# A change to a kernel

A Trainium2 kernel in raw Bass. Each change is traced through the code before it is run; then its result is given, and at the end why.

## The inputs

The reference program's inputs, by name, type and shape:

~~~text
x: float32 [16, 128, 256]
ctx_2048: float32 [16, 128, 256]
g_xattn: float32 [1]
g_ffn: float32 [1]
L0_xattn_Wq: float32 [512, 256]
L0_xattn_Wk: float32 [256, 64]
L0_xattn_Wv: float32 [256, 64]
L0_xattn_Wsk: float32 [256, 64]
L0_xattn_Wsv: float32 [256, 64]
L0_xattn_Wo: float32 [256, 256]
L0_ffn_Wq: float32 [256, 512]
L0_ffn_keys: float32 [4, 128, 2, 64]
L0_ffn_e_down: float32 [2048, 256]
L0_ffn_e_up: float32 [2048, 256]
~~~

## The kernel

This version passes the check below.

~~~python
from contextlib import ExitStack
import numpy as np
import concourse.bass as bass
from concourse import mybir
F32 = mybir.dt.float32
BF16 = mybir.dt.bfloat16
U32 = mybir.dt.uint32
ALU = mybir.AluOpType
ACT = mybir.ActivationFunctionType
AX_X = mybir.AxisListType.X
B, T, HID = 16, 128, 256
KC = HID // 128
NH, NKV, D = 32, 8, 8
NP = NH // 2
W_SSM, W_ATT = 64, 32
QB = 64
K1, K2, K3 = 128, 128, 96
KALL = K1 + K2 + K3
A3_LO = T - K3
Q_PART = [0, 0, 0, 1, 1, 2]
K_PART = [0, 1, 2, 0, 1, 0]
R_QK = len(Q_PART) * D
R_ALIBI, N_ALIBI = R_QK, 3
R_MASK = R_ALIBI + N_ALIBI
R_MAX, N_MAX = R_MASK + QB, 2
ROWS = R_MAX + N_MAX
MASKED = -1e30
FH, FK, DK, NK, E = 4, 8, 64, 128, 2048
NI1 = E // NK
NPICK = FH * FK
NG = T // 4
EPS = 1e-5
STORES = 5 * 16
QK_DMAS = len(Q_PART) * 2 * 16
M_DMAS = N_MAX * 16
NFILL = 12
def program(nc, x, ctx_t, g, wq, wk, wv, wsk, wsv, wo, fwq, keys_t, down_t, up,
            c_ident, c_krows, c_qrows, c_iota2, c_iota1, c_ranks, out):
    st = ExitStack()
    with st:
        def sb(name, shape, dt=F32):
            return st.enter_context(nc.sbuf_tensor(name, shape, dt))
        def ps(name):
            return st.enter_context(nc.psum_tensor(name, [128, 512], F32))
        def sem(name):
            return st.enter_context(nc.semaphore(name))
        wq_sb = sb("wq_sb", [128, 2 * KC, HID])
        wk_sb = sb("wk_sb", [128, 2, KC, NKV * D])
        wv_sb = sb("wv_sb", [128, 2, KC, NKV * D])
        wo_sb = sb("wo_sb", [128, 2, HID])
        fwq_sb = sb("fwq_sb", [128, KC, 2 * FH * DK])
        keys_sb = sb("keys_sb", [128, FH, NK])
        down_sb = sb("down_sb", [128, KC, E])
        up_sb = sb("up_sb", [128, NI1, HID])
        ident = sb("ident", [128, 128])
        iota2 = sb("iota2", [128, NK, NG], BF16)
        iota1 = sb("iota1", [128, 4, NI1, NG], BF16)
        ranks = sb("ranks", [128, FK])
        gates = sb("gates", [128, 2])
        half_neg = sb("half_neg", [128, 1])
        x_in = sb("x_in", [128, HID])
        x_res = sb("x_res", [128, HID])
        ctx_sb = sb("ctx_sb", [128, KC, T])
        stats = sb("stats", [128, 6])
        mv = sb("mv", [128, 2])
        var_eps = sb("var_eps", [128, 1])
        rstd = sb("rstd", [128, 1])
        xn = sb("xn", [128, HID])
        xn_t = sb("xn_t", [128, KC, T])
        qk_parts = sb("qk_parts", [128, 3, 3 * T], BF16)
        qk_rest = sb("qk_rest", [128, 3 * T])
        q_op = sb("q_op", [ROWS, NP, 2, 2 * QB], BF16)
        k_op = sb("k_op", [ROWS, NKV, KALL], BF16)
        v_sb = sb("v_sb", [128, 3, NKV, D + 1])
        m_neg = sb("m_neg", [128, NP, 2])
        mt_parts = sb("mt_parts", [2 * NP, N_MAX, 128], BF16)
        probs = sb("probs", [128, 2, 3, 512])
        rden = sb("rden", [128, 2 * NP])
        o_norm = sb("o_norm", [128, 2 * NP, D])
        o_t = sb("o_t", [128, 2, T])
        x2 = sb("x2", [128, HID])
        stats2 = sb("stats2", [128, 6])
        mv2 = sb("mv2", [128, 2])
        var_eps2 = sb("var_eps2", [128, 1])
        rstd2 = sb("rstd2", [128, 1])
        xn2 = sb("xn2", [128, HID])
        xn2_t = sb("xn2_t", [128, KC, T])
        fq_t = sb("fq_t", [128, FH, T])
        sims = sb("sims", [128, 2, FH, NK])
        top_s = sb("top_s", [128, 2, FH, FK])
        top_i = sb("top_i", [128, 2, FH, FK], U32)
        top_if = sb("top_if", [128, 2 * FH, FK])
        pair_s = sb("pair_s", [128, FH, FK, FK])
        fin_s = sb("fin_s", [128, FH, FK])
        fin_i = sb("fin_i", [128, NPICK], U32)
        rank12 = sb("rank12", [128, 2, NPICK], U32)
        hot_r = sb("hot_r", [128, 2 * NPICK, FK])
        val_r = sb("val_r", [128, 2 * NPICK, FK])
        pick_i = sb("pick_i", [128, 2, NPICK])
        beyond = sb("beyond", [128, NPICK])
        picks = sb("picks", [128, 3, NPICK])
        picks_t = sb("picks_t", [128, 3, NG])
        ib = sb("ib", [128, 2, NG], BF16)
        w_parts = sb("w_parts", [128, 3, NG], BF16)
        w_rest = sb("w_rest", [128, NG])
        hot2 = sb("hot2", [128, NK, NG], BF16)
        hot1 = sb("hot1", [128, 4 * NI1, NG], BF16)
        w_hot1 = sb("w_hot1", [128, 3, 4 * NI1, NG], BF16)
        th = sb("th", [128, 2, 512])
        hs = sb("hs", [128, NI1, T])
        act_t = sb("act_t", [128, NI1, T])
        y = sb("y", [128, HID])
        q_scratch = nc.dram_tensor("q_scratch", (3, D, NP, 2 * T), BF16, kind="Internal").ap()
        k_scratch = nc.dram_tensor("k_scratch", (3, D, NKV, KALL), BF16, kind="Internal").ap()
        score_ps = [ps("score_ps0"), ps("score_ps1")]
        o_ps = ps("o_ps")
        att_ps = ps("att_ps")
        h_ps = [ps("h_ps0"), ps("h_ps1")]
        c_ps = ps("c_ps")
        ffn_ps = ps("ffn_ps")
        coef_ps = [c_ps, h_ps[0], h_ps[1], c_ps]
        att_w_loaded = sem("att_w_loaded")
        ffn_w_loaded = sem("ffn_w_loaded")
        up_loaded = sem("up_loaded")
        x_loaded = sem("x_loaded")
        ctx_loaded = sem("ctx_loaded")
        res_loaded = sem("res_loaded")
        parts_stored = sem("parts_stored")
        operands_loaded = sem("operands_loaded")
        max_loaded = sem("max_loaded")
        out_stored = sem("out_stored")
        setup_done = sem("setup_done")
        wq_scaled = sem("wq_scaled")
        gates_ready = sem("gates_ready")
        var_ready = sem("var_ready")
        rstd_ready = sem("rstd_ready")
        xn_ready = sem("xn_ready")
        xn_transposed = sem("xn_transposed")
        xn_t_ready = sem("xn_t_ready")
        qk_projected = sem("qk_projected")
        v_projected = sem("v_projected")
        v_ready = sem("v_ready")
        first_v_ready = sem("first_v_ready")
        hi_ready = sem("hi_ready")
        rest_ready = sem("rest_ready")
        mid_ready = sem("mid_ready")
        parts_ready = sem("parts_ready")
        max_filled = sem("max_filled")
        max_taken = sem("max_taken")
        max_transposed = sem("max_transposed")
        max_split = sem("max_split")
        scores_filled = sem("scores_filled")
        exp_done = sem("exp_done")
        pv_done = sem("pv_done")
        o_normed = sem("o_normed")
        o_transposed = sem("o_transposed")
        o_t_ready = sem("o_t_ready")
        wo_done = sem("wo_done")
        x2_ready = sem("x2_ready")
        var2_ready = sem("var2_ready")
        rstd2_ready = sem("rstd2_ready")
        xn2_ready = sem("xn2_ready")
        xn2_transposed = sem("xn2_transposed")
        xn2_t_ready = sem("xn2_t_ready")
        fq_projected = sem("fq_projected")
        fq_t_ready = sem("fq_t_ready")
        sims_filled = sem("sims_filled")
        sims_ready = sem("sims_ready")
        hot2_ready = sem("hot2_ready")
        hot1_ready = sem("hot1_ready")
        h_filled = sem("h_filled")
        tanh_done = sem("tanh_done")
        hs_ready = sem("hs_ready")
        coef_filled = sem("coef_filled")
        act_ready = sem("act_ready")
        up_done = sem("up_done")
        y_ready = sem("y_ready")
        dve_step = sem("dve_step")
        block = st.enter_context(nc.Block())
        @block.sync
        def _(sp):
            def load(dst, src, s):
                sp.dma_start(dst, src).then_inc(s, 16)
            load(x_in[:, :], x[0, :, :], x_loaded)
            load(ctx_sb[:, :, :], ctx_t[0, :, :, :], ctx_loaded)
            load(ident[:, :], c_ident[:, :], att_w_loaded)
            load(wq_sb[:, :, :], wq.rearrange("(k p) n -> p k n", p=128), att_w_loaded)
            for a, (kk, vv) in enumerate(((wsk, wsv), (wk, wv))):
                load(wk_sb[:, a], kk.rearrange("(k p) n -> p k n", p=128), att_w_loaded)
                load(wv_sb[:, a], vv.rearrange("(k p) n -> p k n", p=128), att_w_loaded)
            load(k_op[R_ALIBI:ROWS, :, :], c_krows[:, :, :], att_w_loaded)
            load(q_op[R_ALIBI:R_MAX, :, :, :], c_qrows[:, :, :, :], att_w_loaded)
            load(wo_sb[:, :, :], wo[:, :, :], att_w_loaded)
            load(gates[:, :], g[:, :], att_w_loaded)
            def operands(i):
                sp.wait_ge(parts_ready, i + 1)
                load(q_scratch.rearrange("a d n t -> (d n) a t"), qk_parts[:, :, 0:2 * T], parts_stored)
                for a, lo, n, at in ((0, 0, QB, 0), (1, 0, QB, QB), (0, 0, T, K1), (1, A3_LO, K3, K1 + K2)):
                    load(k_scratch[:, :, :, at:at + n].rearrange("a d n t -> (d n) a t"),
                         qk_parts[64 * a:64 * a + 64, :, 2 * T + lo:2 * T + lo + n], parts_stored)
                sp.wait_ge(parts_stored, STORES * (i + 1))
                for r, (pq, pk) in enumerate(zip(Q_PART, K_PART)):
                    rows = slice(D * r, D * r + D)
                    load(q_op[rows, :, :, :].rearrange("r p b t -> r (p b t)"), q_scratch[pq].rearrange("d n t -> d (n t)"), operands_loaded)
                    load(k_op[rows, :, :].rearrange("r n t -> r (n t)"), k_scratch[pk].rearrange("d n t -> d (n t)"), operands_loaded)
            def prefetch(i):
                sp.wait_ge(xn_ready, i)
                load(x_in[:, :], x[i, :, :], x_loaded)
                sp.wait_ge(v_projected, i)
                load(ctx_sb[:, :, :], ctx_t[i, :, :, :], ctx_loaded)
            def residual(i):
                sp.wait_ge(x2_ready, i)
                load(x_res[:, :], x[i, :, :], res_loaded)
            def maxima(i):
                sp.wait_ge(max_split, i + 1)
                for part in range(N_MAX):
                    row = R_MAX + part
                    load(q_op[row:row + 1, :, :, :].rearrange("r p b t -> r (p b) t"), mt_parts[:, part, :], max_loaded)
            def store(j):
                sp.wait_ge(y_ready, j + 1)
                sp.dma_start(out[j, :, :], y[:, :]).then_inc(out_stored, 16)
            operands(0)
            load(fwq_sb[:, :, :], fwq.rearrange("(k p) n -> p k n", p=128), ffn_w_loaded)
            load(keys_sb[:, :, :], keys_t[:, :, :], ffn_w_loaded)
            load(ranks[:, :], c_ranks[:, :], ffn_w_loaded)
            prefetch(1)
            load(x_res[:, :], x[0, :, :], res_loaded)
            load(down_sb[:, :, :], down_t.rearrange("(k p) n -> p k n", p=128), ffn_w_loaded)
            load(iota2[:, :, :], c_iota2[:, :, :], ffn_w_loaded)
            load(iota1[:, :, :, :], c_iota1[:, :, :, :], ffn_w_loaded)
            maxima(0)
            load(up_sb[:, :, :], up.rearrange("(a p) n -> p a n", p=128), up_loaded)
            with sp.Fori(1, B - 1) as i:
                operands(i)
                prefetch(i + 1)
                residual(i)
                maxima(i)
                store(i - 1)
            operands(B - 1)
            residual(B - 1)
            maxima(B - 1)
            store(B - 2)
            store(B - 1)
            sp.wait_ge(out_stored, 16 * B)
        @block.gpsimd
        def _(pool):
            pool.memset(half_neg[:, :], -0.5).then_inc(setup_done, 1)
            pool.memset(v_sb[:, :, :, D:D + 1], 1.0).then_inc(setup_done, 1)
            pool.wait_ge(setup_done, 1)
            def norm1(i):
                pool.wait_ge(var_ready, i + 1)
                pool.tensor_tensor(rstd[:, :], var_eps[:, :], half_neg[:, :], ALU.pow).then_inc(rstd_ready, 1)
            def norm2(i):
                pool.wait_ge(var2_ready, i + 1)
                pool.tensor_tensor(rstd2[:, :], var_eps2[:, :], half_neg[:, :], ALU.pow).then_inc(rstd2_ready, 1)
            norm1(0)
            norm2(0)
            with pool.Fori(1, B) as i:
                norm1(i)
                norm2(i)
        @block.scalar
        def _(act):
            act.wait_ge(att_w_loaded, 10 * 16)
            nc.scalar.mul(wq_sb[:, :, :], wq_sb[:, :, :], float(D) ** -0.5).then_inc(wq_scaled, 1)
            nc.scalar.activation(gates[:, :], gates[:, :], ACT.Tanh).then_inc(gates_ready, 1)
            act.wait_ge(setup_done, 2)
            def att_head(i):
                act.wait_ge(xn_transposed, i + 1)
                nc.scalar.copy(xn_t[:, :, :], att_ps[:, 0:KC * T].rearrange("p (k t) -> p k t", t=T)).then_inc(xn_t_ready, 1)
            def att_parts(i):
                act.wait_ge(qk_projected, i + 1)
                act.wait_ge(parts_stored, STORES * i)
                blocks = "p (h b q) -> p b h q"
                nc.scalar.copy(qk_parts[:, 0, 0:2 * T].rearrange("p (b h q) -> p b h q", b=2, h=2),
                               score_ps[0][:, 0:2 * T].rearrange(blocks, h=2, b=2))
                nc.scalar.copy(qk_parts[:, 0, 2 * T:3 * T], score_ps[0][:, 2 * T:3 * T]).then_inc(hi_ready, 1)
                act.wait_ge(v_projected, i + 1)
                v = score_ps[1][:, 0:3 * NKV * D].rearrange("p (n h d) -> p n h d", n=3, d=D)
                nc.scalar.copy(v_sb[:, 1, :, 0:D], v[:, 1])
                nc.scalar.copy(v_sb[0:K3, 2, :, 0:D], v[0:K3, 2]).then_inc(v_ready, 1)
                act.wait_ge(rest_ready, i + 1)
                nc.scalar.copy(qk_parts[:, 1, :], qk_rest[:, :]).then_inc(mid_ready, 1)
            def ffn_head(j):
                act.wait_ge(xn2_transposed, j + 1)
                nc.scalar.copy(xn2_t[:, :, :], ffn_ps[:, 0:KC * T].rearrange("p (k t) -> p k t", t=T)).then_inc(xn2_t_ready, 1)
            def ffn_sims(j):
                act.wait_ge(fq_projected, j + 1)
                nc.scalar.copy(fq_t[:, :, :], c_ps[:, :].rearrange("p (h t) -> p h t", t=T)).then_inc(fq_t_ready, 1)
                act.wait_ge(sims_filled, j + 1)
                for half in range(2):
                    nc.scalar.copy(sims[:, half], h_ps[half][:, :].rearrange("p (h n) -> p h n", n=NK)).then_inc(sims_ready, 1)
            def tanhs(j):
                for c in range(4):
                    act.wait_ge(h_filled, 4 * j + c + 1)
                    nc.scalar.activation(th[:, c % 2, :], h_ps[c % 2][:, :], ACT.Tanh, scale=0.5).then_inc(tanh_done, 1)
            def exps(i):
                for c in range(4):
                    act.wait_ge(pv_done, 4 * i + c - 1 if c else 4 * i)
                    for s in range(3):
                        n = 3 * c + s
                        keys = K3 if s == 2 else 128
                        act.wait_ge(scores_filled, NFILL * i + n + 1)
                        nc.scalar.activation(probs[0:keys, c % 2, s, :], score_ps[n % 2][0:keys, :], ACT.Exp).then_inc(exp_done, 1)
            def att_tail(i):
                act.wait_ge(o_transposed, i + 1)
                src = att_ps[:, 0:2 * 128].rearrange("p (b h q) -> p h b q", b=2, h=2)
                nc.scalar.copy(o_t[:, :, :].rearrange("p h (b q) -> p h b q", b=2), src).then_inc(o_t_ready, 1)
            att_head(0)
            att_parts(0)
            exps(0)
            att_tail(0)
            with act.Fori(1, B) as i:
                att_head(i)
                ffn_head(i - 1)
                att_parts(i)
                ffn_sims(i - 1)
                tanhs(i - 1)
                exps(i)
                att_tail(i)
            ffn_head(B - 1)
            ffn_sims(B - 1)
            tanhs(B - 1)
        @block.vector
        def _(dve):
            v = nc.vector
            steps = {"n": 0}
            def link(ins):
                steps["n"] += 1
                ins.then_inc(dve_step, 1)
                dve.wait_ge(dve_step, steps["n"])
            def restart():
                dve.sem_clear(dve_step)
                steps["n"] = 0
            def norm(src, stats, mv, var_eps, rstd, xn, var_sem, rstd_sem, i):
                link(v.bn_stats(stats[:, :], src))
                link(v.bn_aggr(mv[:, :], stats[:, :]))
                v.tensor_scalar_add(var_eps[:, :], mv[:, 1:2], EPS).then_inc(var_sem, 1)
                dve.wait_ge(rstd_sem, i + 1)
                return v.tensor_scalar(xn[:, :], src, mv[:, 0:1], rstd[:, 0:1], ALU.subtract, ALU.mult)
            def att_head(i):
                dve.wait_ge(x_loaded, 16 * i + 16)
                dve.wait_ge(xn_transposed, i)
                norm(x_in[:, :], stats, mv, var_eps, rstd, xn, var_ready, rstd_ready, i).then_inc(xn_ready, 1)
            def att_parts(i):
                dve.wait_ge(hi_ready, i + 1)
                blocks, put = "p (h b q) -> p b h q", "p (b h q) -> p b h q"
                v.tensor_tensor(qk_rest[:, 0:2 * T].rearrange(put, b=2, h=2), score_ps[0][:, 0:2 * T].rearrange(blocks, h=2, b=2),
                                qk_parts[:, 0, 0:2 * T].rearrange(put, b=2, h=2), ALU.subtract)
                v.tensor_tensor(qk_rest[:, 2 * T:3 * T], score_ps[0][:, 2 * T:3 * T], qk_parts[:, 0, 2 * T:3 * T],
                                ALU.subtract).then_inc(rest_ready, 1)
                dve.wait_ge(mid_ready, i + 1)
                v.tensor_tensor(qk_parts[:, 2, :], qk_rest[:, :], qk_parts[:, 1, :], ALU.subtract).then_inc(parts_ready, 1)
            def first_v(upper):
                r = slice(64 * upper, 64 * upper + 64)
                src = score_ps[1][r, (1 - upper) * NKV * D:(2 - upper) * NKV * D]
                v.tensor_copy(v_sb[r, 0, :, 0:D], src.rearrange("p (h d) -> p h d", d=D)).then_inc(first_v_ready, 1)
            def top(j, att):
                for half in range(2):
                    dve.wait_ge(sims_ready, 2 * j + half + 1)
                    if att:
                        first_v(half)
                    for h in range(FH):
                        last = v.max(top_s[:, half, h], sims[:, half, h])
                link(last)
                for half in range(2):
                    for h in range(FH):
                        last = v.max_index(top_i[:, half, h], top_s[:, half, h], sims[:, half, h])
                link(v.tensor_tensor(pair_s[:, :, :, :], top_s[:, 0].unsqueeze(3).broadcast_to([128, FH, FK, FK]),
                                     top_s[:, 1].unsqueeze(2).broadcast_to([128, FH, FK, FK]), ALU.add))
                v.tensor_copy(top_if[:, :, :], top_i[:, :, :, :].rearrange("p a h k -> p (a h) k"))
                for h in range(FH):
                    last = v.max(fin_s[:, h], pair_s[:, h].rearrange("p a b -> p (a b)"))
                link(last)
                for h in range(FH):
                    last = v.max_index(fin_i[:, h * FK:(h + 1) * FK], fin_s[:, h], pair_s[:, h].rearrange("p a b -> p (a b)"))
                link(last)
                v.tensor_scalar(rank12[:, 0, :], fin_i[:, :], 3, None, ALU.logical_shift_right)
                link(v.tensor_scalar(rank12[:, 1, :], fin_i[:, :], FK - 1, None, ALU.bitwise_and))
                link(v.tensor_tensor(hot_r[:, :, :],
                                     rank12[:, :, :].rearrange("p a n -> p (a n)").unsqueeze(2).broadcast_to([128, 2 * NPICK, FK]),
                                     ranks[:, :].unsqueeze(1).broadcast_to([128, 2 * NPICK, FK]), ALU.is_equal))
                link(v.tensor_tensor(val_r[:, :, :].rearrange("p (a k) r -> p a k r", k=FK),
                                     hot_r[:, :, :].rearrange("p (a k) r -> p a k r", k=FK),
                                     top_if[:, :, :].unsqueeze(2).broadcast_to([128, 2 * FH, FK, FK]), ALU.mult))
                link(v.tensor_reduce(pick_i[:, :, :].rearrange("p a n -> p (a n)"), val_r[:, :, :], AX_X, ALU.add))
                v.tensor_scalar(beyond[:, :], pick_i[:, 0, :], float(NI1), float(NK - 1), ALU.is_ge, ALU.mult)
                v.tensor_scalar(picks[:, 0, :], pick_i[:, 0, :], float(NI1 - 1), None, ALU.min)
                link(v.tensor_scalar(picks[:, 2, :], fin_s[:, :, :].rearrange("p h k -> p (h k)"), 0.0, 0.5, ALU.max, ALU.mult))
                link(v.tensor_tensor(picks[:, 1, :], pick_i[:, 1, :], beyond[:, :], ALU.max))
                link(v.transpose(picks_t[:, :, :].rearrange("p a g -> p (a g)"), picks[:, :, :].rearrange("p a n -> p (a n)")))
                v.tensor_copy(ib[:, :, :], picks_t[:, 0:2, :])
                link(v.tensor_copy(w_parts[:, 0, :], picks_t[:, 2, :]))
                link(v.tensor_tensor(w_rest[:, :], picks_t[:, 2, :], w_parts[:, 0, :], ALU.subtract))
                v.tensor_tensor(hot2[:, :, :], iota2[:, :, :], ib[:, 1, :].unsqueeze(1).broadcast_to([128, NK, NG]),
                                ALU.is_equal).then_inc(hot2_ready, 1)
                link(v.tensor_copy(w_parts[:, 1, :], w_rest[:, :]))
                v.tensor_tensor(hot1[:, :, :], iota1[:, :, :, :].rearrange("p j a g -> p (j a) g"),
                                ib[:, 0, :].unsqueeze(1).broadcast_to([128, 4 * NI1, NG]), ALU.is_equal)
                link(v.tensor_tensor(w_parts[:, 2, :], w_rest[:, :], w_parts[:, 1, :], ALU.subtract))
                for part in range(3):
                    v.tensor_tensor(w_hot1[:, part], hot1[:, :, :],
                                    w_parts[:, part, :].unsqueeze(1).broadcast_to([128, 4 * NI1, NG]), ALU.mult).then_inc(hot1_ready, 1)
            def hidden(j, c):
                dve.wait_ge(tanh_done, 4 * j + c + 1)
                v.scalar_tensor_tensor(out=hs[:, 4 * c:4 * c + 4, :].rearrange("p a t -> p (a t)"), in0=th[:, c % 2, :],
                                       scalar=1.0, in1=h_ps[c % 2][:, :], op0=ALU.add, op1=ALU.mult).then_inc(hs_ready, 1)
            def maxima(i, n):
                dve.wait_ge(max_filled, NFILL * i + n + 1)
                bank = score_ps[n % 2]
                if n < 4:
                    dst, src = m_neg[:, 4 * n:4 * n + 4, 0], bank[:, :].rearrange("p (a k) -> p a k", k=K1)
                else:
                    m = n - 4
                    dst = m_neg[:, 2 * m:2 * m + 2, 1]
                    src = bank[:, 0:2 * (K2 + K3)].rearrange("p (a k) -> p a k", k=K2 + K3)
                v.tensor_reduce(dst, src, AX_X, ALU.max, negate=True).then_inc(max_taken, 1)
            def max_parts(i):
                dve.wait_ge(max_transposed, i + 1)
                dve.wait_ge(max_loaded, M_DMAS * i)
                mt = att_ps[0:2 * NP, 2 * T:3 * T]
                link(v.tensor_copy(mt_parts[:, 0, :], mt))
                v.tensor_tensor(mt_parts[:, 1, :], mt, mt_parts[:, 0, :], ALU.subtract).then_inc(max_split, 1)
            def activations(j):
                for c in range(4):
                    dve.wait_ge(coef_filled, 4 * j + c + 1)
                    if c == 0:
                        dve.wait_ge(hs_ready, 4 * j + 4)
                    gs = slice(c * 8, c * 8 + 8)
                    view = "p a (j g) -> p g j a"
                    v.tensor_tensor(act_t[:, :, :].rearrange(view, j=4)[:, gs],
                                    coef_ps[c][:, :].rearrange("p (g j a) -> p g j a", j=4, a=NI1),
                                    hs[:, :, :].rearrange(view, j=4)[:, gs], ALU.mult).then_inc(act_ready, 1)
            def ffn_tail(j):
                dve.wait_ge(up_done, j + 1)
                dve.wait_ge(out_stored, 16 * j)
                v.scalar_tensor_tensor(out=y[:, :], in0=ffn_ps[:, HID:2 * HID], scalar=gates[:, 1:2], in1=x2[:, :],
                                       op0=ALU.mult, op1=ALU.add).then_inc(y_ready, 1)
            def att_tail(i):
                dve.wait_ge(pv_done, 4 * i + 4)
                o = o_ps[:, 0:2 * NP * (D + 1)].rearrange("p (n d) -> p n d", d=D + 1)
                link(v.reciprocal(rden[:, :], o[:, :, D]))
                v.tensor_tensor(o_norm[:, :, :], o[:, :, 0:D], rden[:, :].unsqueeze(2).broadcast_to([128, 2 * NP, D]),
                                ALU.mult).then_inc(o_normed, 1)
                dve.wait_ge(wo_done, i + 1)
                dve.wait_ge(res_loaded, 16 * i + 16)
                v.scalar_tensor_tensor(out=x2[:, :], in0=att_ps[:, HID:2 * HID], scalar=gates[:, 0:1], in1=x_res[:, :],
                                       op0=ALU.mult, op1=ALU.add).then_inc(x2_ready, 1)
                dve.wait_ge(x2_ready, i + 1)
                dve.wait_ge(xn2_transposed, i)
                norm(x2[:, :], stats2, mv2, var_eps2, rstd2, xn2, var2_ready, rstd2_ready, i).then_inc(xn2_ready, 1)
            def batch(i, att, ffn):
                j = i - 1
                if att:
                    att_head(i)
                    att_parts(i)
                    dve.wait_ge(v_projected, i + 1)
                    if not ffn:
                        first_v(0)
                        first_v(1)
                if ffn:
                    top(j, att)
                for c in range(4):
                    if ffn:
                        hidden(j, c)
                    if att:
                        for n in range(3 * c, 3 * c + 3):
                            maxima(i, n)
                if att:
                    max_parts(i)
                if ffn:
                    activations(j)
                    ffn_tail(j)
                if att:
                    att_tail(i)
            dve.wait_ge(gates_ready, 1)
            batch(0, True, False)
            with dve.Fori(1, B) as i:
                restart()
                dve.wait_ge(ffn_w_loaded, 6 * 16)
                batch(i, True, True)
            restart()
            batch(B, False, True)
        @block.tensor
        def _(pe):
            mm = nc.tensor.matmul
            def att_head(i):
                pe.wait_ge(xn_ready, i + 1)
                pe.wait_ge(o_t_ready, i)
                for k in range(KC):
                    last = nc.tensor.transpose(att_ps[:, k * T:(k + 1) * T], xn[:, k * 128:(k + 1) * 128], ident[:, :])
                last.then_inc(xn_transposed, 1)
            def ffn_head(j):
                pe.wait_ge(xn2_ready, j + 1)
                for k in range(KC):
                    last = nc.tensor.transpose(ffn_ps[:, k * T:(k + 1) * T], xn2[:, k * 128:(k + 1) * 128], ident[:, :])
                last.then_inc(xn2_transposed, 1)
            def project(i):
                pe.wait_ge(ctx_loaded, 16 * i + 16)
                pe.wait_ge(xn_t_ready, i + 1)
                pe.wait_ge(exp_done, NFILL * i)
                src = [ctx_sb, xn_t]
                for c in range(2):
                    for k in range(2 * KC):
                        mm(score_ps[0][:, c * T:(c + 1) * T], wq_sb[:, k, c * 128:(c + 1) * 128],
                           src[k // KC][:, k % KC, :], start=(k == 0), stop=(k == 2 * KC - 1))
                for a in range(2):
                    for k in range(KC):
                        last = mm(score_ps[0][64 * a:64 * a + 64, 2 * T:3 * T], wk_sb[:, a, k, :], src[a][:, k, :],
                                  start=(k == 0), stop=(k == KC - 1))
                last.then_inc(qk_projected, 1)
                n = NKV * D
                for slot, a, rows, lo, m in ((0, 1, 64, 0, 64), (1, 0, 0, 0, T), (2, 1, 0, A3_LO, K3)):
                    for k in range(KC):
                        last = mm(score_ps[1][rows:rows + m, slot * n:(slot + 1) * n], src[a][:, k, lo:lo + m],
                                  wv_sb[:, a, k, :], start=(k == 0), stop=(k == KC - 1))
                last.then_inc(v_projected, 1)
            def sub_keys(j):
                pe.wait_ge(xn2_t_ready, j + 1)
                pe.wait_ge(act_ready, 4 * j)
                for h in range(FH):
                    for k in range(KC):
                        last = mm(c_ps[:, h * T:(h + 1) * T], fwq_sb[:, k, h * 128:(h + 1) * 128], xn2_t[:, k, :],
                                  start=(k == 0), stop=(k == KC - 1))
                last.then_inc(fq_projected, 1)
                pe.wait_ge(fq_t_ready, j + 1)
                for h in range(FH):
                    for half in range(2):
                        r = slice(64 * half, 64 * half + 64)
                        last = mm(h_ps[half][:, h * NK:(h + 1) * NK], fq_t[r, h, :], keys_sb[r, h, :], start=True, stop=True)
                last.then_inc(sims_filled, 1)
            def hidden(j, c):
                if c < 2:
                    pe.wait_ge(sims_ready, 2 * j + c + 1)
                else:
                    pe.wait_ge(hs_ready, 4 * j + c - 1)
                for a in range(4):
                    for k in range(KC):
                        at = (4 * c + a) * NK
                        last = mm(h_ps[c % 2][:, a * T:(a + 1) * T], down_sb[:, k, at:at + NK], xn2_t[:, k, :],
                                  start=(k == 0), stop=(k == KC - 1))
                last.then_inc(h_filled, 1)
            def max_scores(i, n):
                if n == 0:
                    pe.wait_ge(operands_loaded, QK_DMAS * (i + 1))
                    pe.wait_ge(rest_ready, i + 1)
                elif n == 1:
                    pe.wait_ge(v_ready, i + 1)
                    pe.wait_ge(first_v_ready, 2 * i + 2)
                else:
                    pe.wait_ge(max_taken, NFILL * i + n - 1)
                qb = 0 if n < 4 else 1
                pairs = range(4 * n, 4 * n + 4) if n < 4 else range(2 * (n - 4), 2 * (n - 4) + 2)
                lo, width = (0, K1) if qb == 0 else (K1, K2 + K3)
                for at, p in enumerate(pairs):
                    last = mm(score_ps[n % 2][:, at * width:(at + 1) * width],
                              q_op[0:R_MAX, p, qb, :],
                              k_op[0:R_MAX, p // 2, lo:lo + width], start=True, stop=True)
                last.then_inc(max_filled, 1)
            def transpose_max(i):
                pe.wait_ge(max_taken, NFILL * i + NFILL)
                pe.wait_ge(x2_ready, i)
                nc.tensor.transpose(att_ps[0:2 * NP, 2 * T:3 * T], m_neg[:, :, :].rearrange("p n b -> p (n b)"),
                                    ident[:, :]).then_inc(max_transposed, 1)
            def coefficients(j, c):
                if c == 0:
                    pe.wait_ge(hot2_ready, j + 1)
                    pe.wait_ge(hot1_ready, 3 * j + 3)
                elif c < 3:
                    pe.wait_ge(hs_ready, 4 * j + 2 + c)
                else:
                    pe.wait_ge(act_ready, 4 * j + 1)
                for gi in range(8):
                    gg = 8 * c + gi
                    for part in range(3):
                        last = mm(coef_ps[c][:, gi * 64:(gi + 1) * 64], hot2[:, :, gg], w_hot1[:, part, :, gg],
                                  start=(part == 0), stop=(part == 2))
                last.then_inc(coef_filled, 1)
            def scores(i, c, s):
                n = 3 * c + s
                if n == 0:
                    pe.wait_ge(max_loaded, M_DMAS * (i + 1))
                if n >= 2:
                    pe.wait_ge(exp_done, NFILL * i + n - 1)
                bank = score_ps[n % 2]
                for at in range(2):
                    kv = 2 * c + (at if s == 2 else s)
                    tile = 2 if s == 2 else at
                    qb = 0 if tile == 0 else 1
                    lo, keys = ((0, K1), (K1, K2), (K1 + K2, K3))[tile]
                    last = mm(bank[0:keys, at * 256:(at + 1) * 256], k_op[:, kv, lo:lo + keys],
                              q_op[:, 2 * kv:2 * kv + 2, qb, :], start=True, stop=True)
                last.then_inc(scores_filled, 1)
            def times_v(i, c):
                pe.wait_ge(exp_done, NFILL * i + 3 * c + 3)
                if c == 0:
                    pe.wait_ge(o_normed, i)
                for h in range(2):
                    kv = 2 * c + h
                    for pair in range(2):
                        p = 2 * kv + pair
                        cols = slice(pair * 128, pair * 128 + 128)
                        cols2 = slice(256 + pair * 128, 256 + pair * 128 + 128)
                        cols3 = slice(h * 256 + pair * 128, h * 256 + pair * 128 + 128)
                        w = D + 1
                        o0, o1 = o_ps[:, p * w:(p + 1) * w], o_ps[:, (NP + p) * w:(NP + p + 1) * w]
                        mm(o0, probs[:, c % 2, h, cols], v_sb[:, 0, kv, :], start=True, stop=True)
                        mm(o1, probs[:, c % 2, h, cols2], v_sb[:, 1, kv, :], start=True, stop=False)
                        last = mm(o1, probs[0:K3, c % 2, 2, cols3], v_sb[0:K3, 2, kv, :], start=False, stop=True)
                last.then_inc(pv_done, 1)
            def up_project(j, a):
                if a == 0:
                    pe.wait_ge(act_ready, 4 * j + 4)
                    pe.wait_ge(y_ready, j)
                last = mm(ffn_ps[:, HID:2 * HID], act_t[:, a, :], up_sb[:, a, :], start=(a == 0), stop=(a == NI1 - 1))
                if a == NI1 - 1:
                    last.then_inc(up_done, 1)
            def att_tail(i):
                pe.wait_ge(o_normed, i + 1)
                for qb in range(2):
                    last = nc.tensor.transpose(att_ps[:, qb * 128:(qb + 1) * 128],
                                               o_norm[:, qb * NP:(qb + 1) * NP, :].rearrange("p n d -> p (n d)"), ident[:, :])
                last.then_inc(o_transposed, 1)
                pe.wait_ge(o_t_ready, i + 1)
                for h in range(2):
                    last = mm(att_ps[:, HID:2 * HID], o_t[:, h, :], wo_sb[:, h, :], start=(h == 0), stop=(h == 1))
                last.then_inc(wo_done, 1)
            def batch(i, att, ffn):
                j = i - 1
                if att:
                    att_head(i)
                if ffn:
                    ffn_head(j)
                if att:
                    project(i)
                if ffn:
                    sub_keys(j)
                for c in range(4):
                    if ffn:
                        hidden(j, c)
                    if att:
                        for n in range(3 * c, 3 * c + 3):
                            max_scores(i, n)
                if att:
                    transpose_max(i)
                if ffn:
                    for c in range(4):
                        coefficients(j, c)
                for c in range(4):
                    if att:
                        for s in range(3):
                            scores(i, c, s)
                    if ffn:
                        for a in range(4 * c, 4 * c + 4):
                            up_project(j, a)
                    if att and c:
                        times_v(i, c - 1)
                if att:
                    times_v(i, 3)
                    att_tail(i)
            pe.wait_ge(att_w_loaded, 10 * 16)
            pe.wait_ge(wq_scaled, 1)
            pe.wait_ge(setup_done, 2)
            batch(0, True, False)
            pe.wait_ge(ffn_w_loaded, 6 * 16)
            pe.wait_ge(up_loaded, 16)
            with pe.Fori(1, B) as i:
                batch(i, True, True)
            batch(B, False, True)
def constants():
    import ml_dtypes
    bf = ml_dtypes.bfloat16
    keys = np.concatenate([np.arange(QB), np.arange(QB), np.arange(T), np.arange(A3_LO, T)])
    window = np.concatenate([np.full(QB, W_SSM), np.full(QB, W_ATT), np.full(K2, W_SSM), np.full(K3, W_ATT)])
    first = np.concatenate([np.zeros(K1), np.full(K2 + K3, QB)])
    delta = first[None, :] + np.arange(QB)[:, None] - keys[None, :]
    krows = np.concatenate([
        np.broadcast_to(keys, (N_ALIBI, KALL)),
        np.where((delta >= 0) & (delta < window[None, :]), 0.0, MASKED),
        np.ones((N_MAX, KALL)),
    ])
    krows = np.broadcast_to(krows[:, None, :], (ROWS - R_ALIBI, NKV, KALL)).astype(bf)
    slope = np.power(np.float32(2.0), (-8.0 * np.arange(NH, dtype=np.float32) / NH).astype(np.float32)).astype(np.float32)
    rest, parts = slope, []
    for _ in range(N_ALIBI):
        parts.append(rest.astype(bf))
        rest = rest - parts[-1].astype(np.float32)
    qrows = np.zeros((R_MAX - R_ALIBI, NP, 2, 2, QB), bf)
    qrows[:N_ALIBI] = np.stack(parts).reshape(N_ALIBI, NP, 1, 2, 1)
    qrows[N_ALIBI:] = np.eye(QB)[:, None, None, None, :]
    qrows = qrows.reshape(R_MAX - R_ALIBI, NP, 2, 2 * QB)
    iota2 = np.broadcast_to(np.arange(NK)[None, :, None], (128, NK, NG)).astype(bf)
    own = np.arange(128)[:, None] // 32 == np.arange(4)[None, :]
    iota1 = np.where(own[:, :, None], np.arange(NI1)[None, None, :], -1)
    iota1 = np.broadcast_to(iota1[..., None], (128, 4, NI1, NG)).astype(bf)
    return {
        "c_ident": np.eye(128, dtype=np.float32), "c_krows": krows, "c_qrows": qrows,
        "c_iota2": iota2, "c_iota1": iota1,
        "c_ranks": np.broadcast_to(np.arange(FK, dtype=np.float32), (128, FK)),
    }
def kernel(x, ctx_2048, g_xattn, g_ffn, L0_xattn_Wq, L0_xattn_Wk, L0_xattn_Wv, L0_xattn_Wsk, L0_xattn_Wsv,
           L0_xattn_Wo, L0_ffn_Wq, L0_ffn_keys, L0_ffn_e_down, L0_ffn_e_up):
    import concourse.bacc as bacc
    from concourse.bass_utils import run_bass_kernel_spmd
    a = np.asarray
    arrays = {
        "x": a(x),
        "ctx_t": a(ctx_2048).transpose(0, 2, 1).reshape(B, KC, 128, T).transpose(0, 2, 1, 3),
        "g": np.broadcast_to(np.concatenate([a(g_xattn), a(g_ffn)]), (128, 2)),
        "wq": a(L0_xattn_Wq).reshape(2 * HID, NP, 2, D).transpose(0, 2, 3, 1).reshape(2 * HID, HID),
        "wk": a(L0_xattn_Wk).reshape(HID, NKV, D).transpose(0, 2, 1).reshape(HID, NKV * D),
        "wv": a(L0_xattn_Wv),
        "wsk": a(L0_xattn_Wsk).reshape(HID, NKV, D).transpose(0, 2, 1).reshape(HID, NKV * D),
        "wsv": a(L0_xattn_Wsv),
        "wo": a(L0_xattn_Wo).reshape(NP, 2, D, HID).transpose(0, 2, 1, 3).reshape(128, 2, HID),
        "fwq": a(L0_ffn_Wq),
        "keys_t": a(L0_ffn_keys).transpose(2, 3, 0, 1).reshape(2 * DK, FH, NK),
        "down_t": a(L0_ffn_e_down).T, "up": a(L0_ffn_e_up),
        **constants(),
    }
    nc = bacc.Bacc("TRN2", target_bir_lowering=False, num_devices=1)
    aps = []
    for name, v in arrays.items():
        arrays[name] = v = np.ascontiguousarray(v)
        aps.append(nc.dram_tensor(name, v.shape, mybir.dt.from_np(v.dtype), kind="ExternalInput").ap())
    aps.append(nc.dram_tensor("out", (B, T, HID), F32, kind="ExternalOutput").ap())
    program(nc, *aps)
    r = run_bass_kernel_spmd(nc, [arrays], core_ids=[0])
    return r.results[0]["out"]
~~~

## The check

Each version is built for the chip and then run in the instruction-level simulator with its race detector on. The run must end, and the outputs must be finite and agree with the reference within bounds. A version can fail by a data race, a semaphore race, a deadlock, NaN or inf, wrong values, a read of memory that it has not written, or a refusal by the build. The simulator fills memory that was never written with NaN and refuses most reads of bytes that still belong to an earlier tile. The race detector takes semaphore waits and drains, with what follows from them, as order. Queue order serves between TensorE's matmuls and transposes, except in the row-tile case below; on another engine it does not order a compute instruction's write after an earlier compute instruction's read, whatever the distance. It also counts as data races, when nothing orders them, two engines on one PSUM bank and 32-partition quadrant, reads included; two matmuls from different row tiles of one tiling mode into one bank and quadrant; and two Pool instructions in which different Q7 cores both read or both write the same 16 partitions, the cores being counted from each operand's start partition. A wait on an engine's compute instruction covers its earlier compute instructions. Most reads of SBUF or PSUM bytes last written under another tensor's name are refused, padding included.

## Change 1, to the kernel above

~~~diff
--- before.py
+++ after.py
@@ -219,6 +219,7 @@
             def store(j):
                 sp.wait_ge(y_ready, j + 1)
                 sp.dma_start(out[j, :, :], y[:, :]).then_inc(out_stored, 16)
+                sp.wait_ge(out_stored, 16 * j + 16)
             operands(0)
             load(fwq_sb[:, :, :], fwq.rearrange("(k p) n -> p k n", p=128), ffn_w_loaded)
             load(keys_sb[:, :, :], keys_t[:, :, :], ffn_w_loaded)
@@ -232,16 +233,15 @@
             load(up_sb[:, :, :], up.rearrange("(a p) n -> p a n", p=128), up_loaded)
             with sp.Fori(1, B - 1) as i:
                 operands(i)
-                prefetch(i + 1)
                 residual(i)
                 maxima(i)
                 store(i - 1)
+                prefetch(i + 1)
             operands(B - 1)
             residual(B - 1)
             maxima(B - 1)
             store(B - 2)
             store(B - 1)
-            sp.wait_ge(out_stored, 16 * B)
         @block.gpsimd
         def _(pool):
             pool.memset(half_neg[:, :], -0.5).then_inc(setup_done, 1)
@@ -432,7 +432,6 @@
                                     hs[:, :, :].rearrange(view, j=4)[:, gs], ALU.mult).then_inc(act_ready, 1)
             def ffn_tail(j):
                 dve.wait_ge(up_done, j + 1)
-                dve.wait_ge(out_stored, 16 * j)
                 v.scalar_tensor_tensor(out=y[:, :], in0=ffn_ps[:, HID:2 * HID], scalar=gates[:, 1:2], in1=x2[:, :],
                                        op0=ALU.mult, op1=ALU.add).then_inc(y_ready, 1)
             def att_tail(i):
@@ -516,7 +515,6 @@
                 last.then_inc(v_projected, 1)
             def sub_keys(j):
                 pe.wait_ge(xn2_t_ready, j + 1)
-                pe.wait_ge(act_ready, 4 * j)
                 for h in range(FH):
                     for k in range(KC):
                         last = mm(c_ps[:, h * T:(h + 1) * T], fwq_sb[:, k, h * 128:(h + 1) * 128], xn2_t[:, k, :],
@@ -610,7 +608,6 @@
             def up_project(j, a):
                 if a == 0:
                     pe.wait_ge(act_ready, 4 * j + 4)
-                    pe.wait_ge(y_ready, j)
                 last = mm(ffn_ps[:, HID:2 * HID], act_t[:, a, :], up_sb[:, a, :], start=(a == 0), stop=(a == NI1 - 1))
                 if a == NI1 - 1:
                     last.then_inc(up_done, 1)
~~~

### Trace

1. The diff, hunk by hunk.
- `store(j)`: SP now also runs `sp.wait_ge(out_stored, 16 * j + 16)` after issuing the store of `y`.
- SP loop: `prefetch(i + 1)` (`x_in`, `ctx_sb`, `x_loaded`, `ctx_loaded`) moves from after `operands(i)` to after `store(i - 1)`. The final `sp.wait_ge(out_stored, 16 * B)` goes.
- `ffn_tail`: the Vector wait `out_stored >= 16 * j` before writing `y` goes.
- `sub_keys`: the PE wait `act_ready >= 4 * j` before writing `c_ps` goes.
- `up_project`: the PE wait `y_ready >= j` before writing `ffn_ps[:, HID:2 * HID]` goes.

2. Does the run still end with all stores landed? The stores run j = 0..13 in the loop (i = 1..14), then 14 and 15. `store(15)` waits for `out_stored` 256 = 16 * B, so the dropped wait is reproduced. Each wait follows its own store and precedes the next, so only one store's increments are ever in flight. The full sixteen is awaited, which the Trainium skill's DMA page requires. No ambiguous wait arises here.

3. Can the moved `prefetch` deadlock?
- Trip i = 1: `operands(1)` needs `parts_ready` 2, from Vector batch 1, whose x and ctx came from `prefetch(1)` in the prologue.
- `residual(1)` needs `x2_ready` 1 from batch 0. `maxima(1)` needs `max_split` 2, and `store(0)` needs `y_ready` 1, both in batch 1.
- Batch 1 needs `operands_loaded`, `max_loaded` and `res_loaded`, all issued on SP before the store wait. Nothing in batch 1 needs x[2].
- `prefetch(2)` then waits for `xn_ready` 2 and `v_projected` 2, already reached or sure to be.
- Trip 14 has the same shape: `store(13)` needs `y_ready` 14 from batch 14, then `prefetch(15)` feeds batch 15.
- The tail `operands(15)` uses that data. No cycle is present.

4. `sub_keys(j)` writes `c_ps`, last read by `activations(j - 1)` at c = 3, since `coef_ps[3]` is `c_ps`. With `act_ready >= 4 * j` gone, what holds PE back? For j = 1 (batch 2), `pe.wait_ge(xn2_t_ready, 2)` needs the Activation copy, which needs `xn2_transposed` 2, which needs `xn2_ready` 2. That comes from Vector `att_tail(1)` in batch 1, issued after `activations(0)` in the same batch. A wait on an engine's compute instruction covers its earlier compute instructions, so the read is over. For j = 15 in batch 16, `xn2_ready` 16 comes from `att_tail(15)` in batch 15, after `activations(14)`. This removal holds throughout.

5. `up_project(j, 0)` overwrites the upper half of the `ffn_ps` bank, read by `ffn_tail(j - 1)`. PE passed `pe.wait_ge(xn2_ready, j + 1)` in `ffn_head(j)` of the same batch. That increment comes from `att_tail(j)`, which follows `ffn_tail(j - 1)` on Vector. For j = 1, `xn2_ready` 2 comes after `ffn_tail(0)`. The transposes into the lower half of the same bank are covered by the same wait.

6. `y` is one buffer: Vector `ffn_tail(j)` writes it while the DMA of `store(j - 1)` may still read it. Does `x_loaded` replace the removed wait? In loop trip i, SP waits for `out_stored` 16 * i after `store(i - 1)`, and only then issues the x load for i + 1. Vector batch i + 1 starts with `dve.wait_ge(x_loaded, 16 * i + 16)` for its own index, so its `ffn_tail(i)` is ordered after the store.
- Batch 2, j = 1: x[2] is loaded after `store(0)` landed. Ordered.
- Batch 8, j = 7: x[8] is loaded in trip 7, after `store(6)`. Ordered.
- Batch 15, j = 14: x[15] is loaded in trip 14, after `store(13)`. Ordered.

7. The last batch is `batch(B, False, True)`, with att false, so `att_head` and its `x_loaded` wait are absent. Its `ffn_tail(15)` writes `y`; `store(14)`, issued in the SP tail, reads it. Does anything else connect them? Vector waits in that batch are on `sims_ready`, `tanh_done`, `coef_filled`, `hs_ready`, `up_done` 16 and `dve_step`. Their sources are PE, Activation and Vector itself. PE's waits there (`xn2_ready`, `xn2_t_ready`, `fq_t_ready`, `sims_ready`, `hs_ready`, `hot2_ready`, `hot1_ready`, `act_ready`) and Activation's (`xn2_transposed`, `fq_projected`, `sims_filled`, `h_filled`) never reach SP after `store(14)`. SP's last loads for others, `maxima(15)`, precede that store. The new wait for `out_stored` 240 stops only SP, delaying `store(15)`; Vector is not held.

8. Other effects: `x_in` and `ctx_sb` overwrites keep their `xn_ready` and `v_projected` waits, merely later. No operand or shape changes.

9. Weighing: the two PE removals are covered, and `y` is covered up to batch 15 through the prefetch. The final write of `y` by `ffn_tail(15)` is unordered with the DMA read of `store(14)`. The long last batch probably lets the store land in time, so values would likely be right, but a detector that takes waits and drains, with what follows from them, as order should report the pair on any schedule. The forecast is a data race on `y`.

Verdict before the run: it fails with a data race (chance of passing: 4 in 100).

### Result

The version failed with a data race.

~~~text
RaceCondition: Single-core race (core 0)
WRITE(y) without proper synchronization with prior op READ(y) that updates out_stored to 240, but this WRITE only waited on out_stored >= 224. The prior op is SDMA packets on HWDGE queue of SP (qSPDynamicHW) engines 0,1,2,3,4,5,6,7,8,9,10,11,12,13,14,15 (#383 on engine 0).
Prior Instruction I-183 :  SP DMACopy wait:S[y_ready]>=15 out=[dt.float32@out_set+458752:[[256, 128], [1, 256]]] in=[dt.float32@y_set:[[256, 128], [1, 256]]] queue=qSPDynamicHW mode=Copy oob_is_err=True cce_op=AluOpType.bypass single_packet=False ant_dge_precooked=True  update:S[out_stored]+=16
Current Instruction I-739 : DVE TensorScalarPtr wait:S[up_done]>=16 out=[dt.float32@y_set:[[256, 128], [1, 256]]] in=[dt.float32@ffn_ps_set+256:[[512, 128], [1, 256]], dt.float32@gates_set+1:[[2, 128], [1, 1]], dt.float32@x2_set:[[256, 128], [1, 256]]] op0=AluOpType.mult reverse0=False op1=AluOpType.add reverse1=False apply_transpose=False is_tensor_scalar_addr=False is_scalar_tensor_tensor=True is_tensor_tensor_scan=False negate_second_output=False  update:S[y_ready]++1
~~~

## Trying a fix

Step 7 found this fault: I-739 is `ffn_tail(15)` writing `y`, with `out_stored` known only to 224 through x[15]. I-183 is `store(14)`, whose landing means 240. Vector must wait for 240; only `batch(B, False, True)` lacks the prefetch cover, so the wait goes there.

~~~diff
--- before.py
+++ after.py
@@ -479,4 +479,5 @@
                 batch(i, True, True)
             restart()
+            dve.wait_ge(out_stored, 16 * (B - 1))
             batch(B, False, True)
         @block.tensor
~~~

Vector now passes `out_stored` 240 before `ffn_tail(15)`, so the read by `store(14)` is over. That store needs only `y_ready` 15 from batch 15, so no deadlock arises. The increments of `store(15)` need `y_ready` 16, hence come after the new wait and cannot blur its count. Batches up to 15 stay ordered by `x_loaded`, and steps 4 and 5 cover the PE removals. A fault hidden behind the first one is the small remaining risk. Chance of passing: 95 in 100.

The patched version passed the check.

The run confirms that ordering the last batch after `store(14)` cures the race in the simulator; the patched version was not run on a chip. The wait stands ahead of all of `batch(B, False, True)`, which is more order than needed: only `ffn_tail(15)` writes `y`. It also holds `top`, `hidden` and `activations` of that batch until the store has landed. The loop stays without a direct Vector wait on `out_stored`.

## Why change 1 failed

The rule comes from the check: only semaphore waits and drains, with what follows from them, order a Vector write after a DMA read. Before the change, `dve.wait_ge(out_stored, 16 * j)` in `ffn_tail` gave that order directly in every batch, the last one included.

On a chip nothing holds Vector back either, so rows of output 14 could receive output 15's values; the long last batch makes that unlikely, and it was not run.

The trace in hindsight. Step 7 decided it: the final batch has no path from the store of output 14 to Vector. Step 6's inherited order up to batch 15 holds and agrees with the count that the message gives Vector. The patched version passes without restoring the waits on `act_ready` in `sub_keys` and `y_ready` in `up_project`, and with the moved `prefetch`, which settles steps 3, 4 and 5 for the simulator.

To carry over. When a direct wait is dropped because a load issued after the awaited store carries the order, check the peeled last batch, where the consumer of that load may be absent while the shared buffer is still written.
